# A change to a kernel

A Trainium2 kernel in Tile. Each change is traced through the code before it is run; then its result is given, and at the end why.

## The inputs

The reference program's inputs, by name, type and shape:

~~~text
x: float32 [12500, 256]
src: int32 [200000]
dst: int32 [200000]
edge_weight: float32 [200000]
L0_gnn_W: float32 [256, 256]
L0_gnn_b: float32 [256]
L0_gnn_W1: float32 [256, 256]
L0_gnn_b1: float32 [256]
L0_gnn_W2: float32 [256, 256]
L0_gnn_b2: float32 [256]
L0_mix_w_qkv: float32 [256, 768]
L0_mix_b_qkv: float32 [768]
L0_mix_kln_g: float32 [32]
L0_mix_kln_b: float32 [32]
L0_mix_vln_g: float32 [32]
L0_mix_vln_b: float32 [32]
L0_mix_w1: float32 [256, 256]
L0_mix_b1: float32 [256]
L0_mix_w2: float32 [256, 256]
L0_mix_b2: float32 [256]
L0_ffn_gamma: float32 [256]
L0_ffn_beta: float32 [256]
L0_ffn_Wr: float32 [256, 8]
L0_ffn_br: float32 [8]
L0_ffn_W1: float32 [8, 256, 512]
L0_ffn_b1: float32 [8, 512]
L0_ffn_W2: float32 [8, 512, 256]
L0_ffn_b2: float32 [8, 256]
~~~

## The kernel

This version passes the check below. Parts that the changes do not touch are left out, as marked.

~~~python
import numpy as np
import concourse.bass as bass
import concourse.tile as tile
from concourse import mybir
F32 = mybir.dt.float32
I32 = mybir.dt.int32
BF = mybir.dt.bfloat16
FR = mybir.dt.float32r
AF = mybir.ActivationFunctionType
OP = mybir.AluOpType
AX = mybir.AxisListType
N = 12500
D = 256
E = 200000
NB = 98
NP = NB * 128
NR = NP + 256
LAST = N - (NB - 1) * 128
T = 1563
TP = E - (T - 1) * 128
GT = 4
NG = (T + GT - 1) // GT
NZ = 4
EPS = 1e-5
HEADS, HC = 8, 32
NE = 8
H = 512
CAP = NP + 256
NS = NE * CAP
PW = D + 1 + NE
BB = 7
NBB = NB // BB
BW = D + NE
PRE = 2
LA = 4
STAGES = (4, 6, 8, 10, 12, NBB)
KS = [(2 * a * BB * 128 - NE * 255) // 256 for a in STAGES[:-1]] + [(2 * N + NE * 255) // 256]
ND = 3
NX = 3
WAIT = 9
SK = 2
W2AT = 5
RATE = 1.5
LN_ = 8
DR, DA = 112, 16
LF = 1.1
OB = 5
LQ = 4
DQ = 5
LAG = 7
def nodes(b):
    return LAST if b == NB - 1 else 128
def build(tc, nc, d):
    from contextlib import ExitStack
    PSUM, DRAM = bass.MemoryType.PSUM, bass.MemoryType.DRAM
    ve, ac, gp, pe, sp = nc.vector, nc.scalar, nc.gpsimd, nc.tensor, nc.sync
    out = d['out']
    es = ExitStack()
    with es:
        es.enter_context(tc.manual_schedule(engines={mybir.EngineType.SP}))
        cst = es.enter_context(tc.tile_pool(name="cst", bufs=1))
        dr = es.enter_context(tc.tile_pool(name="dr", bufs=1, space=DRAM))
        xnt = dr.tile([NR, D], F32, name="xnt")
        dvt = dr.tile([NR, 1], F32, name="dvt")
        clt = dr.tile([T, 128], I32, name="clt")
        rwt = dr.tile([T, 128], F32, name="rwt")
        zt = [dr.tile([NR, D], F32, name=f"zt{k}") for k in range(NZ)]
        bst = dr.tile([NP, BW], F32, name="bst")
        xTt = dr.tile([128, 2, NP], F32, name="xTt")
        w1t = dr.tile([NE * 128, 2 * H + 4], F32, name="w1t")
        slots = dr.tile([NS + 256, PW], F32, name="slots")
        b2t = dr.tile([3, NE * D], BF, name="b2t")
        def ct(shape, name, dt=F32):
            return cst.tile(shape, dt, name=name)
        e12 = ExitStack()
        c12 = e12.enter_context(tc.tile_pool(name="c12", bufs=1))
        low = c12.tile([128, 128], F32, name="low")
        bdm = c12.tile([128, 128], F32, name="bdm")
        hd4 = c12.tile([128, 4], F32, name="hd4")
        sums = c12.tile([128, 2, 2], F32, name="sums")
        zer = c12.tile([128, D], F32, name="zer")
# ... lines 82 to 90 left out
        with tc.tile_pool(name="ini", bufs=1) as ini:
            ti = ini.tile([128, 128], I32, name="ti")
            gp.iota(ti, pattern=[[1, 128]], base=0, channel_multiplier=0)
            ve.tensor_copy(iot, ti)
            pi = ini.tile([128, 1], I32, name="pi")
            gp.iota(pi, pattern=[[0, 1]], base=0, channel_multiplier=1)
            ve.tensor_copy(pid, pi)
            hf = ini.tile([128, 128], F32, name="hf")
            hp = ini.tile([128, 1], F32, name="hp")
            ve.tensor_single_scalar(ti, ti, 5, op=OP.logical_shift_right)
            ve.tensor_single_scalar(pi, pi, 5, op=OP.logical_shift_right)
            ve.tensor_copy(hf, ti)
            ve.tensor_copy(hp, pi)
            ve.tensor_scalar(out=bdm, in0=hf, scalar1=hp, scalar2=None, op0=OP.is_equal)
            ve.tensor_scalar(out=hd4, in0=iot[:, 0:4], scalar1=hp, scalar2=None, op0=OP.is_equal)
        ve.tensor_scalar(out=idn, in0=iot, scalar1=pid, scalar2=None, op0=OP.is_equal)
        ve.tensor_scalar(out=low, in0=iot, scalar1=pid, scalar2=None, op0=OP.is_le)
        ve.tensor_scalar(out=upb, in0=iot, scalar1=pid, scalar2=None, op0=OP.is_gt)
# ... lines 109 to 112 left out
        ve.tensor_scalar(out=im8, in0=io8, scalar1=-8.0, scalar2=None, op0=OP.add)
        ve.tensor_scalar(out=spare, in0=pid, scalar1=float(NP), scalar2=None, op0=OP.add)
# ... lines 115 to 117 left out
        onf = c12.tile([128, 128], F32, name="onf")
# ... lines 119 to 121 left out
        ve.tensor_single_scalar(vld, pid, float(LAST), op=OP.is_lt)
        ve.tensor_scalar(out=tok, in0=iot[:, 0:NB], scalar1=128.0, scalar2=pid, op0=OP.mult, op1=OP.add)
# ... lines 124 to 131 left out
        with e12:
            edg = e12.enter_context(tc.tile_pool(name="edg", bufs=1))
            ed = edg.tile([128, 3, T], F32, name="ed")
            rel = edg.tile([128, T], F32, name="rel")
            bsi = edg.tile([1, NG], I32, name="bsi")
            fl = edg.tile([1, 1], I32, name="fl")
# ... lines 138 to 142 left out
def rsqrt(nc, pool, out, a, shape):
    ve = nc.vector
    r = pool.tile(shape, F32, name="rsq_r")
    q = pool.tile(shape, F32, name="rsq_q")
    nc.scalar.activation(out=r, in_=a, func=AF.Sqrt)
    ve.reciprocal(r, r)
    ve.tensor_tensor(out=q, in0=r, in1=r, op=OP.mult)
    ve.tensor_tensor(out=q, in0=q, in1=a, op=OP.mult)
    ve.tensor_scalar(out=q, in0=q, scalar1=-0.5, scalar2=1.5, op0=OP.mult, op1=OP.add)
    ve.tensor_tensor(out=out, in0=r, in1=q, op=OP.mult)
def rsqrt_bits(nc, pool, out, a, shape):
    ve = nc.vector
    y = pool.tile(shape, F32, name="rsb_y")
    h = pool.tile(shape, F32, name="rsb_h")
    q = pool.tile(shape, F32, name="rsb_q")
    yi = y.bitcast(I32)
    ve.tensor_single_scalar(yi, a.bitcast(I32), 1, op=OP.logical_shift_right)
    ve.tensor_scalar(out=yi, in0=yi, scalar1=-1.0, scalar2=float(0x5f3759df), op0=OP.mult, op1=OP.add)
    ve.tensor_single_scalar(h, a, -0.5, op=OP.mult)
    for k in range(3):
        ve.tensor_tensor(out=q, in0=y, in1=h, op=OP.mult)
        ve.tensor_tensor(out=q, in0=q, in1=y, op=OP.mult)
        ve.scalar_tensor_tensor(out=out if k == 2 else y, in0=q, scalar=1.5, in1=y, op0=OP.add, op1=OP.mult)
def outside(ve, pool, rel):
    of = pool.tile([128, T], F32, name="of", bufs=1)
    o2 = pool.tile([128, T], F32, name="o2", bufs=1)
    ve.tensor_single_scalar(of, rel, 0.0, op=OP.is_lt)
    ve.tensor_single_scalar(o2, rel, 128.0, op=OP.is_ge)
    ve.tensor_tensor(out=of, in0=of, in1=o2, op=OP.add)
    ve.memset(of[TP:, T - 1:T], 0.0)
    return of
class V:
    def __init__(self, m):
        self.__dict__.update(m)
def phase1(m):
    v = V(m)
    tc, nc, d = v.tc, v.nc, v.d
    ve, ac, gp, pe, sp = v.ve, v.ac, v.gp, v.pe, v.sp
# ... lines 181 to 185 left out
    with tc.tile_pool(name="p1c", bufs=1) as pc, tc.tile_pool(name="p1", bufs=3) as p1, \
            tc.tile_pool(name="p1s", bufs=3) as p1s, tc.tile_pool(name="p1x", bufs=3) as p1x, \
            tc.tile_pool(name="ldp", bufs=2, space=v.PSUM) as ldp, \
            tc.tile_pool(name="p1p", bufs=2, space=v.PSUM) as pp, tc.tile_pool(name="p1d", bufs=1, space=v.PSUM) as pd, late:
        ld = early.enter_context(tc.tile_pool(name="ld", bufs=1))
        full = rest - 1
        e0, e1 = nf * 128 * 128, (T - 1) * 128
        a = ld.tile([128, 3, nf + 1, 128], F32, name="a")
        ai = ld.tile([128, 2, nf + 1, 128], I32, name="ai")
        def edge_load(k):
            t = a[:, 2] if k == 2 else ai[:, k]
            s = d[("src", "dst", "edge_weight")[k]]
            sp.dma_start(t[:, :nf], s[0:e0].rearrange("(c t p) -> t c p", t=128, p=128))
            sp.dma_start(t[:full, nf], s[e0:e1].rearrange("(t p) -> t p", p=128))
            sp.dma_start(t[full:rest, nf, 0:TP], s[e1:E].rearrange("(t p) -> t p", p=TP))
        def edge_turn(k):
            if k < 2:
                ve.tensor_copy(a[:, k], ai[:, k])
            for c0 in range(0, nf + 1, 4):
                pt = ldp.tile([128, 4, 128], F32, name="pt")
                w = 0
                for c in range(c0, min(c0 + 4, nf + 1)):
                    n = 128 if c < nf else rest
                    pe.transpose(pt[:, c - c0, :n], a[:n, k, c], v.idn[:n, :n])
                    w += n
                ac.activation(out=ed[:, k, c0 * 128:c0 * 128 + w], in_=pt.rearrange("p c e -> p (c e)")[:, :w], func=AF.Copy)
# ... lines 212 to 219 left out
        lo = pc.tile([128, T], F32, name="lo")
        da = pc.tile([128, T], BF, name="da")
        db = pc.tile([128, T], BF, name="db")
        ve.tensor_copy(ri, ed[:, 0])
        ve.tensor_single_scalar(ri, ri, 4, op=OP.logical_shift_right)
        ve.tensor_single_scalar(qi, ri, 9363, op=OP.mult)
        ve.tensor_single_scalar(qi, qi, 16, op=OP.logical_shift_right)
        ve.scalar_tensor_tensor(out=lo, in0=qi, scalar=-float(DR), in1=ed[:, 0], op0=OP.mult, op1=OP.add)
        ve.tensor_single_scalar(ri, qi, 9363, op=OP.mult)
        ve.tensor_single_scalar(ri, ri, 16, op=OP.logical_shift_right)
        ve.tensor_copy(da, ri)
        ve.scalar_tensor_tensor(out=db, in0=ri, scalar=-7.0, in1=qi, op0=OP.mult, op1=OP.add)
        nq = LQ * LN_
        ka = pc.tile([128, DA, nq], BF, name="ka")
        ve.tensor_copy(ka, v.iot[:, :DA, None].to_broadcast([128, DA, nq]))
        deg = pd.tile([DR, DR], F32, name="deg")
        def edge_columns():
            edge_turn(1)
        def edge_tables():
            sp.dma_start(v.clt[0:nf * 128].rearrange("(c t) p -> t c p", t=128), ai[:, 1, :nf])
            sp.dma_start(v.clt[nf * 128:], ai[:rest, 1, nf])
            sp.dma_start(v.rwt[0:nf * 128].rearrange("(c t) p -> t c p", t=128), a[:, 0, :nf])
            sp.dma_start(v.rwt[nf * 128:], a[:rest, 0, nf])
        def windows():
            fr = p1s.tile([128, 128], F32, name="fr", bufs=1)
            ve.tensor_scalar(out=fr, in0=v.iot, scalar1=0.0, scalar2=v.pid, op0=OP.mult, op1=OP.add)
            ve.tensor_single_scalar(fr, fr, 0.0, op=OP.is_equal)
            pb = ldp.tile([128, NG], F32, name="pb", bufs=1)
            pe.matmul(pb, fr, ed[:, 1, 0:T:GT], start=True, stop=True)
            bs = p1s.tile([128, NG], F32, name="bs", bufs=1)
# ... lines 250 to 259 left out
        def strays():
            of = outside(ve, late.pool, rel)
            mx = p1s.tile([128, 1], F32, name="mx", bufs=1)
            ve.tensor_reduce(out=mx, in_=of, axis=AX.X, op=OP.max)
            pm = ldp.tile([128, NG], F32, name="pb", bufs=1)[:, 0:1]
            pe.matmul(pm, v.onf, mx, start=True, stop=True)
            ve.tensor_copy(v.fl, pm[0:1])
        def zeros(i):
            zb = v.zer[:, None, :]
            rows = slice(i * BB * 128, (i + 1) * BB * 128)
            for t in v.zt:
                sp.dma_start(t[rows].rearrange("(k p) f -> p k f", p=128), zb.to_broadcast([128, BB, D]))
            if i == NBB - 1:
                for t in [v.xnt, v.out] + v.zt:
                    sp.dma_start(t[NP:].rearrange("(k p) f -> p k f", p=128), zb.to_broadcast([128, 2, D]))
                sp.dma_start(v.dvt[NP:].rearrange("(k p) o -> p (k o)", p=128), v.zer[:, 0:2])
        def change():
            early.close()
            late.pool = late.enter_context(tc.tile_pool(name="p1y", bufs=2))
        st = {}
        def ln_load(i):
            x = p1x.tile([128, BB, D], F32, name="x")
            if i == NBB - 1:
                ve.memset(x[:, BB - 1], 0.0)
                sp.dma_start(x[:, :BB - 1], d['x'][i * BB * 128:(NB - 1) * 128].rearrange("(b p) f -> p b f", p=128))
                sp.dma_start(x[:LAST, BB - 1], d['x'][(NB - 1) * 128:N])
            else:
                sp.dma_start(x, d['x'][i * BB * 128:(i + 1) * BB * 128].rearrange("(b p) f -> p b f", p=128))
            st[i] = dict(x=x)
            zeros(i)
        def ln_sum(i):
            s = st[i]
            s['sm'] = p1s.tile([128, BB], F32, name="sm")
            s['nm'] = p1s.tile([128, BB], F32, name="nm")
            s['sq'] = p1s.tile([128, BB], F32, name="sq")
            s['nb'] = p1s.tile([128, BB], F32, name="nb")
            for j in range(BB):
                jk = p1s.tile([128, D], F32, name="jk")
                ac.activation(out=jk, in_=s['x'][:, j], func=AF.Identity, accum_out=s['sm'][:, j:j + 1])
            ve.tensor_single_scalar(s['nm'], s['sm'], -1.0 / D, op=OP.mult)
            ve.tensor_single_scalar(v.mu[:, i * BB:(i + 1) * BB], s['sm'], 1.0 / D, op=OP.mult)
        def ln_sq(i):
            s = st[i]
            for j in range(BB):
                jk = p1s.tile([128, D], F32, name="jk")
                ac.activation(out=jk, in_=s['x'][:, j], func=AF.Square, bias=s['nm'][:, j:j + 1],
                              accum_out=s['sq'][:, j:j + 1])
            r = v.rs[:, i * BB:(i + 1) * BB]
            ve.tensor_scalar(out=s['sq'], in0=s['sq'], scalar1=1.0 / D, scalar2=EPS, op0=OP.mult, op1=OP.add)
            rsqrt(nc, p1s, r, s['sq'], [128, BB])
            ve.tensor_tensor(out=s['nb'], in0=s['nm'], in1=r, op=OP.mult)
        def ln_out(i):
# ... lines 312 to 317 left out
            xT = late.pool.tile([128, 2, BB * 128], F32, name="xT")
            for j in range(BB):
                pt = pp.tile([128, 2, 128], F32, name="pt")
# ... lines 321 to 335 left out
        for q in range(nd):
            t0 = q * LN_
            n = min(LN_, T - t0)
            if q % LQ == 0:
                n4 = min(nq, T - t0)
                oa = p1.tile([128, DA, nq], BF, name="oa", bufs=2)
                ob = p1.tile([128, 7, nq], BF, name="ob", bufs=2)
                wb = p1.tile([128, nq, 7], F32, name="wb", bufs=2)
# ... lines 344 to 349 left out
            ol = p1.tile([128, LN_, DR], F32, name="ol", bufs=OB)
            ow = p1.tile([128, LN_, DA, 7], F32, name="ow", bufs=OB)
            (ve if q % DQ == DQ - 1 else gp).tensor_tensor(
                out=ow[:, :n], in0=oa[:, :, r0:r0 + n].rearrange("p a n -> p n a")[:, :, :, None].to_broadcast([128, n, DA, 7]),
                in1=wb[:, r0:r0 + n, None, :].to_broadcast([128, n, DA, 7]), op=OP.mult)
# ... lines 355 to 367 left out
        dg = pc.tile([DR, DR], F32, name="dg")
        mk = pc.tile([DR, DR], F32, name="mk")
        ve.tensor_single_scalar(dg, deg, 1.0, op=OP.add)
        ve.tensor_single_scalar(mk, dg, 0.0, op=OP.is_gt)
        ve.tensor_single_scalar(dg, dg, 1.1754944e-38, op=OP.max)
        rsqrt(nc, pc, dg, dg, [DR, DR])
        ve.tensor_tensor(out=dg, in0=dg, in1=mk, op=OP.mult)
        pt = pp.tile([128, 2, 128], F32, name="pt")
        pe.transpose(pt[:DR, 0, :DR], dg, v.idn[:DR, :DR])
        dT = pc.tile([DR, DR], F32, name="dT")
# ... lines 378 to 381 left out
        db_ = pc.tile([NB, 128], F32, name="db_")
        sp.dma_start(db_, v.dvt[0:NP].rearrange("(b p) o -> b (p o)", p=128))
        pt = pp.tile([128, 2, 128], F32, name="pt")
        pe.transpose(pt[:, 0, :NB], db_, v.idn[:NB, :NB])
        ve.tensor_copy(v.dinv, pt[:, 0, :NB])
class Once:
    def __init__(self, pool):
        self.pool = pool
    def tile(self, shape, dt, name):
        n = int(np.prod(shape[1:]))
        tag = next(k for k in (8, 128, 512, 1028) if n <= k)
        return self.pool.tile(shape, dt, name=name, tag=f"o{tag}_{dt}", bufs={8: 12, 128: 4, 512: 4, 1028: 1}[tag])
class Prep:
    def __init__(self, m):
        self.__dict__.update(m)
    def col(self, t, src):
        self.ac.dma_start(t, src.rearrange("(c p) -> p c", p=128))
    def wide(self, t, src):
        self.ac.dma_start(t, src.rearrange("(c p) f -> p c f", p=128))
    def ps(self, shape):
        return self.wps.tile([128, 512], F32, name="w")[:shape[0], :shape[1]]
    def transposed(self, dst, src):
        for c in range(2):
            w = self.ps([128, 256])
            for q in range(2):
                self.pe.transpose(w[:, q * 128:(q + 1) * 128], src[:, q, c * 128:(c + 1) * 128], self.idn)
            self.ve.tensor_copy(dst[:, c], w)
    def split3(self, name, row, n, r3=None):
        if r3 is None:
            r3 = self.wt.tile([3, n], BF, name=name)
        r = row
        for k in range(3):
            p = self.rows.tile([1, n], BF, name="sp", tag="row", bufs=3)
            self.ve.tensor_copy(p, r)
            self.ac.dma_start(r3[k:k + 1], p)
            if k < 2:
                f = self.rows.tile([1, n], F32, name="sf", tag="row", bufs=3)
                self.ve.tensor_copy(f, p)
                r2 = self.rows.tile([1, n], F32, name="sr", tag="row", bufs=3)
                self.ve.tensor_tensor(out=r2, in0=r, in1=f, op=OP.subtract)
                r = r2
        return r3
    def centred(self, dst, src, p):
        for k in range(2):
            part = src[:, :, HC * (k + 1):HC * (k + 2)]
            s = self.tmp.tile([128, HEADS], F32, name="cs")
            self.ve.tensor_reduce(out=s[:p], in_=part, axis=AX.X, op=OP.add)
            self.ve.tensor_single_scalar(s[:p], s[:p], 1.0 / HC, op=OP.mult)
            self.ve.tensor_tensor(out=dst[:, k], in0=part, in1=s[:p, :, None].to_broadcast([p, HEADS, HC]),
                                  op=OP.subtract)
    def kv_weights(self):
        d, ve = self.d, self.ve
        self.wqkv = self.wt.tile([128, 2, 3 * D], F32, name="wqkv")
        self.wide(self.wqkv, d['L0_mix_w_qkv'])
        self.wkv = self.wt.tile([128, 2, 2 * D], F32, name="wkv")
# ... lines 437 to 439 left out
        br = self.rows.tile([1, 3 * D], F32, name="br")
        self.ac.dma_start(br, d['L0_mix_b_qkv'].rearrange("(o f) -> o f", o=1))
        bk = self.rows.tile([1, 2 * D], F32, name="bk")
        self.centred(bk.rearrange("p (k h x) -> p k h x", k=2, h=HEADS), br.rearrange("p (h x) -> p h x", h=HEADS), 1)
        self.bkv3 = self.split3("bkv3", bk, 2 * D)
        self.acc = self.aps.tile([128, 2, 136], F32, name="acc")
    def kv_block(self, b):
        ac, pe = self.ac, self.pe
        n = nodes(b)
        j = b % BB
        if j == 0:
            self.xk = self.tmp.tile([128, 2, BB * 128], F32, name="xk")
            ac.dma_start(self.xk, self.xTt[:, :, b * 128:(b + BB) * 128])
            self.kr = self.tmp.tile([128, BB, 2 * D], F32, name="kr", tag="t14")
            self.ks = self.tmp.tile([128, BB, 4, 4], F32, name="ks")
# ... lines 455 to 461 left out
        q = self.tmp.tile([128, 512], F32, name="q")
        ac.activation(out=q[:n], in_=pk[:n], func=AF.Square)
        self.ve.tensor_reduce(out=self.ks[:n, j].rearrange("p c h -> p (c h)"),
                              in_=q[:n].rearrange("p (h x) -> p h x", x=HC), axis=AX.X, op=OP.add)
        ac.activation(out=self.kr[:n, j], in_=pk[:n], func=AF.Copy)
    def kv_norm(self):
        ve = self.ve
        s = self.ks
        f = s.rearrange("p b c h -> p (b c h)")
        ve.tensor_scalar(out=f, in0=f, scalar1=1.0 / HC, scalar2=EPS, op0=OP.mult, op1=OP.add)
        rsqrt(self.nc, self.tmp, f, f, [128, BB * 16])
        rr = self.tmp.tile([128, BB, 2, 4], F32, name="rr")
        ve.tensor_tensor(out=rr, in0=s[:, :, 0:2], in1=s[:, :, 2:4], op=OP.mult)
        kn = self.tmp.tile([128, BB, 2, 132], F32, name="kn", tag="t7")
# ... lines 476 to 481 left out
    def kv_sum(self, b, kr, kn, s):
        pe = self.pe
        n = nodes(b)
        j = b % BB
        for c in range(2):
            pe.matmul(self.acc[:, c, 0:132], kr[:n, j, D + c * 128:D + (c + 1) * 128], kn[:n, j, c],
                      start=(b == 0 and c == 0), stop=False, skip_group_check=True)
            pe.matmul(self.acc[:, c, 132:136], kr[:n, j, c * 128:(c + 1) * 128], s[:n, j, c], start=False,
                      stop=(b == NB - 1 and c == 1), skip_group_check=True)
    def kv_batch(self, i):
        if i:
            prev = self.kv_norm()
        for j in range(BB):
            if i:
                self.kv_sum((i - 1) * BB + j, *prev)
            if i < NBB:
                self.kv_block(i * BB + j)
            yield
    def mix_weights(self):
        d, ve, pe = self.d, self.ve, self.pe
        t = self.once
        A = t.tile([128, 2, 136], F32, name="A")
        ve.tensor_copy(A, self.acc)
        for c in range(2):
            for o in (128, 132):
                u4 = t.tile([128, 4], F32, name="u4")
                ve.scalar_tensor_tensor(out=u4, in0=A[:, c, o:o + 4], scalar=1.0, in1=self.hd4, op0=OP.mult, op1=OP.mult,
                                        accum_out=self.sums[:, c, o // 4 - 32:o // 4 - 31])
        g = self.wt.tile([128, 4, HC], F32, name="gk")
        h = self.wt.tile([128, 4, HC], F32, name="hk")
        self.ac.dma_start(g, d['L0_mix_kln_g'][None, None, :].to_broadcast([128, 4, HC]))
        self.ac.dma_start(h, d['L0_mix_kln_b'][None, None, :].to_broadcast([128, 4, HC]))
        gv = t.tile([128, 1], F32, name="gv")
        bv = t.tile([128, 1], F32, name="bv")
# ... lines 516 to 520 left out
        bq = t.tile([128, 2], F32, name="bq")
# ... lines 522 to 525 left out
        w1 = self.wt.tile([128, 2, D], F32, name="mw1")
        self.wide(w1, d['L0_mix_w1'])
        b1 = t.tile([128, 2], F32, name="mb1")
        self.col(b1, d['L0_mix_b1'])
        wq = t.tile([128, 2, D], F32, name="wq")
        wqT = t.tile([128, 2, D], F32, name="wqT")
# ... lines 532 to 535 left out
        P = t.tile([128, 2, D], F32, name="P")
        for c in range(2):
            sm = t.tile([128, 128], F32, name="sm")
# ... lines 539 to 541 left out
            G = t.tile([128, 128], F32, name="G")
            u = t.tile([128, 128], F32, name="u")
            sv = t.tile([128, 1], F32, name="sv")
# ... lines 545 to 554 left out
        self.M = self.wt.tile([128, 2, D], F32, name="M")
# ... lines 556 to 560 left out
        self.mc = self.wt.tile([128, 2], F32, name="mc")
# ... lines 562 to 566 left out
    def node_weights(self):
        d, ve, pe = self.d, self.ve, self.pe
        t = self.once
        self.gam = self.wt.tile([128, 2], F32, name="gam")
        self.bet = self.wt.tile([128, 2], F32, name="bet")
        self.col(self.gam, d['L0_ffn_gamma'])
        self.col(self.bet, d['L0_ffn_beta'])
        wr = t.tile([128, 2, NE], F32, name="wr")
        self.wide(wr, d['L0_ffn_Wr'])
        rb = t.tile([128, NE], F32, name="rb")
# ... lines 577 to 584 left out
        for c in range(2):
            bb = t.tile([128, 128], F32, name="bb")
            ve.tensor_scalar(out=bb, in0=self.onf, scalar1=self.bet[:, c:c + 1], scalar2=None, op0=OP.mult)
            pe.matmul(w, bb, wr[:, c], start=(c == 0), stop=(c == 1))
        ve.tensor_tensor(out=self.cbc, in0=w, in1=rb, op=OP.add)
        wa = t.tile([128, 2, D], F32, name="wa")
        wb = t.tile([128, 2, D], F32, name="wb")
        waT = t.tile([128, 2, D], F32, name="waT")
# ... lines 593 to 600 left out
        b0 = t.tile([128, 2], F32, name="gb0")
        b1 = t.tile([128, 2], F32, name="gb1")
        self.col(b0, d['L0_gnn_b'])
        self.col(b1, d['L0_gnn_b1'])
        for j in range(2):
            w = self.ps([128, 1])
            for c in range(2):
                pe.matmul(w, wb[:, c, j * 128:(j + 1) * 128], b0[:, c:c + 1], start=(c == 0), stop=(c == 1))
            ve.tensor_tensor(out=self.bg[:, j:j + 1], in0=w, in1=b1[:, j:j + 1], op=OP.add)
        self.mw2 = self.wt.tile([128, 2, BW], F32, name="mw2")
        for dst, name in ((self.w2e, 'L0_gnn_W2'), (self.mw2, 'L0_mix_w2')):
            w2 = t.tile([128, 2, D], F32, name="w2")
            w2T = t.tile([128, 2, D], F32, name="w2T")
            self.wide(w2, d[name])
            self.transposed(w2T, w2)
            for i in range(2):
                w = self.ps([128, NE])
                for c in range(2):
                    pe.matmul(w, w2T[:, c, i * 128:(i + 1) * 128], self.wrp[:, c], start=(c == 0), stop=(c == 1))
                ve.tensor_copy(dst[:, i, D:], w)
                ve.tensor_copy(dst[:, i, 0:D], w2[:, i])
        self.sc = self.wt.tile([128, 3, NB], F32, name="sc")
        ve.tensor_single_scalar(self.sc[:, 0], self.rs, 1.0, op=OP.add)
        ve.scalar_tensor_tensor(out=self.sc[:, 1], in0=self.mu, scalar=-1.0, in1=self.rs, op0=OP.mult, op1=OP.mult)
        ve.reciprocal(self.sc[:, 2], self.rs)
        ve.tensor_single_scalar(self.sc[:, 2], self.sc[:, 2], 1.0, op=OP.add)
        self.ms = self.wt.tile([128, NB, NE], F32, name="ms")
        ve.tensor_tensor(out=self.ms, in0=self.mu[:, :, None].to_broadcast([128, NB, NE]),
                         in1=self.sbc[:, None, :].to_broadcast([128, NB, NE]), op=OP.mult)
        rr = t.tile([1, BW], F32, name="rr")
        r2 = t.tile([1, D], F32, name="r2")
        self.ac.dma_start(rr[:, 0:D], d['L0_gnn_b2'][None, :])
        self.ac.dma_start(r2, d['L0_mix_b2'][None, :])
        ve.tensor_tensor(out=rr[:, 0:D], in0=rr[:, 0:D], in1=r2, op=OP.add)
        c0 = t.tile([128, 2], F32, name="c0")
        c1 = t.tile([128, 2], F32, name="c1")
        self.col(c0, d['L0_gnn_b2'])
        self.col(c1, d['L0_mix_b2'])
        ve.tensor_tensor(out=c0, in0=c0, in1=c1, op=OP.add)
# ... lines 640 to 644 left out
    def expert_weights(self, e):
        d, ve, pe = self.d, self.ve, self.pe
        t = self.once
        o = t.tile([128, 2 * H + 4], F32, name="eo")
        w1 = o[:, 0:2 * H].rearrange("p (c f) -> p c f", c=2)
        self.wide(w1, d['L0_ffn_W1'][e])
        b1 = t.tile([128, 4], F32, name="eb1")
        self.col(b1, d['L0_ffn_b1'][e])
        w = self.ps([128, 4])
        for j in range(4):
            for c in range(2):
                pe.matmul(w[:, j:j + 1], w1[:, c, j * 128:(j + 1) * 128], self.bet[:, c:c + 1], start=(c == 0), stop=(c == 1))
        ve.tensor_tensor(out=o[:, 2 * H:], in0=w, in1=b1, op=OP.add)
        for c in range(2):
            ve.tensor_scalar(out=w1[:, c], in0=w1[:, c], scalar1=self.gam[:, c:c + 1], scalar2=None, op0=OP.mult)
        self.ac.dma_start(self.w1t[e * 128:(e + 1) * 128], o)
        b2 = t.tile([1, D], F32, name="eb2")
        self.ac.dma_start(b2, d['L0_ffn_b2'][e][None, :])
        self.split3(None, b2, D, self.b2t[:, e * D:(e + 1) * D])
    def mix_load(self, k):
        n = min(512, NP - k * 512)
        t2 = self.tmp.tile([128, 2, 1024], F32, name="t2", tag="t14")
# ... lines 667 to 679 left out
    def mix_hidden(self, k):
# ... lines 681 to 687 left out
        self.gT = self.tmp.tile([128, 2, 512], F32, name="gT", tag="t7")
# ... lines 689 to 694 left out
    def mix_block(self, b):
        ve, ac, pe = self.ve, self.ac, self.pe
# ... lines 697 to 705 left out
        xr = t.tile([128, D], F32, name="xr", bufs=3)
        ac.activation(out=xr, in_=self.xb[:, j], func=AF.Identity, scale=sc[:, 0, b:b + 1], bias=sc[:, 1, b:b + 1])
        o = t.tile([128, BW], F32, name="o", bufs=5)
        ve.tensor_tensor(out=o[:, 0:D], in0=w[:, 0:D], in1=xr, op=OP.add)
        ve.tensor_tensor(out=o[:, D:], in0=w[:, D:BW], in1=self.ms[:, b], op=OP.add)
        ve.scalar_tensor_tensor(out=o[:, D:], in0=w[:, BW:BW + NE], scalar=sc[:, 2, b:b + 1], in1=o[:, D:],
                                op0=OP.mult, op1=OP.add)
        self.ac.dma_start(self.bst[b * 128:(b + 1) * 128], o)
class Edges:
    def __init__(self, m):
        self.__dict__.update(m)
        self.G = {}
        self.e3 = self.e12.enter_context(self.tc.tile_pool(name="e3", bufs=LA + 1))
        self.e2 = self.e12.enter_context(self.tc.tile_pool(name="e2", bufs=3))
    @staticmethod
    def tiles(g):
        return range(g * GT, min(T, g * GT + GT))
    def load(self, g, scales=True):
        s = self.G[g] = {}
        n = len(self.tiles(g)) * 128
        s['r'] = r = self.sp.value_load(self.bsi[0:1, g:g + 1], min_val=0, max_val=N - 1)
        s['rb'] = self.e3.tile([128, GT * 128], F32, name="rb")
        s['xw'] = self.e3.tile([128, D], F32, name="xw")
        self.sp.dma_start(s['rb'][:, :n], self.rwt[g * GT:g * GT + n // 128].rearrange("(o t) p -> o (t p)", o=1)
                          .to_broadcast([128, n]))
        self.sp.dma_start(s['xw'], self.xnt[bass.ds(r, 128), :])
        if scales:
            self.load_scales(g)
    def load_scales(self, g):
        s = self.G[g]
        s['dw'] = self.e3.tile([128, 1], F32, name="dw")
        self.sp.dma_start(s['dw'], self.dvt[bass.ds(s['r'], 128), :])
    def onehots(self, g):
        ve, e2 = self.ve, self.e2
        s = self.G[g]
        s['oh'] = e2.tile([128, GT, 128], F32, name="oh")
        s['sm'] = e2.tile([128, GT, 128], F32, name="sm")
        cnt = e2.tile([128, GT], F32, name="cnt")
# ... lines 744 to 752 left out
        tt = e2.tile([128, GT], F32, name="tt")
        ve.scalar_tensor_tensor(out=tt[:, :n], in0=cnt[:, :n], scalar=1.0, in1=self.ed[:, 1, sl], op0=OP.is_gt, op1=OP.mult)
        s['ix'] = self.e3.tile([128, GT], I32, name="ix", bufs=8)
        ve.tensor_tensor(out=s['ix'][:, :n], in0=tt[:, :n], in1=self.ed[:, 0, sl], op=OP.add)
    def expand(self, g):
        s = self.G[g]
        n = len(self.tiles(g))
        pb = self.bps.tile([128, GT, 128], F32, name="pb")
        for j in range(n):
            self.pe.matmul(pb[:, j], s['oh'][:, j], s['sm'][:, j], start=True, stop=True)
        s['b'] = self.e2.tile([128, GT, 128], F32, name="b")
        self.ac.activation(out=s['b'][:, :n], in_=pb[:, :n], func=AF.Copy, scale=s['dw'])
    def send(self, g):
        s = self.G.pop(g)
        n = len(self.tiles(g))
        ms = self.e2.tile([128, GT, D], F32, name="ms")
        for j0 in range(0, n, 2):
            k = min(2, n - j0)
            pm = self.mps.tile([128, 2, D], F32, name="pm")
# ... lines 772 to 779 left out
def phase2(m):
    v = V(m)
    tc, eg = v.tc, v.eg
    with tc.tile_pool(name="wt", bufs=1) as wt, tc.tile_pool(name="mt", bufs=2) as tmp, tc.tile_pool(name="on", bufs=1) as on, \
            tc.tile_pool(name="bps", bufs=2, space=v.PSUM) as bps, tc.tile_pool(name="mps", bufs=2, space=v.PSUM) as mps, \
            tc.tile_pool(name="wps", bufs=3, space=v.PSUM) as wps, tc.tile_pool(name="aps", bufs=1, space=v.PSUM) as aps:
# ... lines 786 to 804 left out
        at = pos = 0
# ... lines 806 to 819 left out
def stragglers(m):
    v = V(m)
    tc, nc, d = v.tc, v.nc, v.d
    ve, ac, gp, pe, sp = v.ve, v.ac, v.gp, v.pe, v.sp
    with tc.tile_pool(name="sl", bufs=2) as sl, \
            tc.tile_pool(name="sps", bufs=2, space=v.PSUM) as sps:
        flag = nc.values_load(v.fl[0:1, 0:1], min_val=0, max_val=128)
        with tc.If(flag > 0):
            of = outside(ve, sl, v.rel)
            with tc.For_i(0, T, 1) as i:
                c3 = sl.tile([128, 3], F32, name="c3")
                ve.tensor_copy(c3, v.ed[:, :, bass.ds(i, 1)].rearrange("p k o -> p (k o)"))
                o1 = sl.tile([128, 1], F32, name="o1")
                ve.tensor_copy(o1, of[:, bass.ds(i, 1)])
                ci = sl.tile([128, 1], I32, name="ci")
                sp.dma_start(ci, v.clt[bass.ds(i, 1), :].rearrange("o p -> p o"))
                rb = sl.tile([128, 128], F32, name="rb1")
                sp.dma_start(rb, v.rwt[bass.ds(i, 1), :].to_broadcast([128, 128]))
                g = sl.tile([128, D], F32, name="g")
                dv = sl.tile([128, 1], F32, name="dv")
# ... lines 840 to 845 left out
                dm = sl.tile([128, 128], F32, name="dm")
                cn = sl.tile([128, 1], F32, name="cn")
# ... lines 848 to 850 left out
                tt = sl.tile([128, 1], F32, name="tt1")
                ve.scalar_tensor_tensor(out=tt, in0=cn, scalar=1.0, in1=c3[:, 1:2], op0=OP.is_gt, op1=OP.mult)
                ix = sl.tile([128, 1], I32, name="ix1")
                ve.tensor_tensor(out=ix, in0=tt, in1=c3[:, 0:1], op=OP.add)
                ps = sps.tile([128, D], F32, name="ps1")
                pe.matmul(ps, dm, g, start=True, stop=True)
                ms = sl.tile([128, D], F32, name="ms1")
                ac.activation(out=ms, in_=ps, func=AF.Copy)
                gp.indirect_dma_start(out=v.zt[0][:, :], out_offset=bass.IndirectOffsetOnAxis(ap=ix, axis=0),
                                      in_=ms, in_offset=None, compute_op=OP.add, bounds_check=NR - 1, oob_is_err=True)
def phase3(m):
    v = V(m)
    tc, nc, d = v.tc, v.nc, v.d
    ve, ac, gp, pe, sp = v.ve, v.ac, v.gp, v.pe, v.sp
    def stage(i):
        return next(p for p, n in enumerate(STAGES) if i < n)
    def apart(ins, *groups):
        for g in groups:
            tc.declare_no_dep(ins.ins, group=g, reason="other rows")
    def after(ins, done):
        for x in done:
            tc.add_manual_dep(ins.ins, x.name, mybir.DependencyInfo(mybir.DependencyClass.Sync, mybir.DependencyReason.DATA),
                              reason="rows of its stage")
# ... lines 874 to 876 left out
    with tc.tile_pool(name="r", bufs=1) as r, \
            tc.tile_pool(name="nl", bufs=ND) as nl, tc.tile_pool(name="nt", bufs=2) as nt, \
            tc.tile_pool(name="ns", bufs=2) as ns, tc.tile_pool(name="nq", bufs=1) as nq, \
            tc.tile_pool(name="fl", bufs=2) as fl, tc.tile_pool(name="ft", bufs=2) as ft, \
            tc.tile_pool(name="np1", bufs=1, space=v.PSUM) as np1, tc.tile_pool(name="np2", bufs=2, space=v.PSUM) as np2, \
            tc.tile_pool(name="fp1", bufs=1, space=v.PSUM) as fp1, \
            tc.manual_schedule(engines={mybir.EngineType.SP, mybir.EngineType.PE}):
        w2h = r.tile([128, NE, 4, D], FR, name="w2h")
        w2l = r.tile([128, NE, 4, D], FR, name="w2l")
        b23 = r.tile([3, NE * D], BF, name="b23")
        run = r.tile([128, NE], F32, name="run")
        rowb = r.tile([128, NE], F32, name="rowb")
        pw = r.tile([1, NE], I32, name="pw")
        def big(shape):
            w = fl.tile([128, 2 * H + 4], F32, name="w")[:, 0:int(np.prod(shape))]
            return w.rearrange("p (a b) -> p a b", b=shape[1])
        def pad_rows():
            p = fl.tile([128, 2, PW], F32, name="x")
            ve.memset(p, 0.0)
            for j in range(2):
                ve.tensor_single_scalar(p[:, j, D:D + 1], v.spare, float(j * 128), op=OP.add)
            return p
        def w2_load(e):
            w = big([4, D])
            sp.dma_start(w, d['L0_ffn_W2'][e].rearrange("(c p) f -> p c f", p=128))
            ve.tensor_copy(w2h[:, e], w)
            ve.tensor_tensor(out=w2l[:, e], in0=w, in1=w2h[:, e], op=OP.subtract)
        U, X = {}, {}
        def load(u):
            s = U[u] = {}
            rows = slice(u * 256, (u + 1) * 256)
            for k in range(NZ):
                s[k] = nl.tile([128, 2, D], F32, name=f"z{k}")
                sp.dma_start(s[k], v.zt[k][rows].rearrange("(b p) f -> p b f", p=128))
            s['xn'] = nl.tile([128, 2, D], F32, name="xn", bufs=NX)
            sp.dma_start(s['xn'], v.xnt[rows].rearrange("(b p) f -> p b f", p=128))
        def load_base(u):
            s = U[u]
            s['bs'] = nl.tile([128, 2, BW], F32, name="bs")
            sp.dma_start(s['bs'], v.bst[u * 256:(u + 1) * 256].rearrange("(b p) f -> p b f", p=128))
        def node_turn(u):
# ... lines 918 to 927 left out
            pz = np1.tile([128, 2, 2, 128], F32, name="pz")
# ... lines 929 to 931 left out
            s['zT'] = nt.tile([128, 2, 256], F32, name="zT", bufs=1)
            ac.activation(out=s['zT'], in_=pz.rearrange("p c j n -> p c (j n)"), func=AF.Copy)
        def node_hidden(u):
            s = U[u]
            ph = np1.tile([128, 2, 256], F32, name="nh")
            s['hT'] = nt.tile([128, 2, 256], F32, name="hT", bufs=SK - 1)
            for o in range(2):
                for c in range(2):
                    pe.matmul(ph[:, o], v.wg[:, c, o * 128:(o + 1) * 128], s['zT'][:, c], start=(c == 0), stop=(c == 1))
            for o in range(2):
                ac.activation(out=s['hT'][:, o], in_=ph[:, o], func=AF.Relu, bias=v.bg[:, o:o + 1])
        def node_out(u, j):
            s = U[u]
            i, k = divmod(u * 2 + j, BB)
            if k == 0:
                X[i] = dict(xe=ns.tile([128, BB, PW], F32, name="xe", bufs=3), mv=ns.tile([128, BB, 2], F32, name="mv"))
            x = X[i]
            px = np2.tile([128, BW], F32, name="px")
# ... lines 950 to 952 left out
            st = nt.tile([128, 6], F32, name="st")
# ... lines 954 to 957 left out
        def t(name, w=BB):
            return nq.tile([128, w], F32, name=name)
        def t8(name):
            return nq.tile([128, BB, NE], F32, name=name)
        def bc(a):
            return a[:, :, None].to_broadcast([128, BB, NE])
        def b8(a):
            return a[:, None, :].to_broadcast([128, BB, NE])
# ... lines 966 to 984 left out
        def choose(i):
# ... lines 986 to 988 left out
            for k in range(2):
                mk, eq, ik = t(f"mk{k}"), t8(f"eq{k}"), t(f"ik{k}")
                ok = ns.tile([128, BB, NE], F32, name=f"ok{k}")
# ... lines 992 to 1002 left out
            se = s['se'] = ns.tile([128, BB, NE], BF, name="se")
# ... lines 1004 to 1026 left out
        def normed(i, j):
            s = X[i]
            ac.activation(out=s['xe'][:, j, 0:D], in_=s['xe'][:, j, 0:D], func=AF.Identity, scale=s['rr'][:, j:j + 1],
                          bias=s['nb'][:, j:j + 1])
        def places(i):
            s = X[i]
            se = s['se']
            pp = np2.tile([128, 2, BB, NE], F32, name="pp", tag="px")
# ... lines 1035 to 1045 left out
            for k in range(2):
# ... lines 1047 to 1049 left out
                qi = ns.tile([128, BB], I32, name=f"qi{k}")
                ve.tensor_copy(qi, qs)
                s['qi'].append(qi)
        def dispatch(i, j):
            s = X[i]
            n = nodes(i * BB + j)
            for k in range(2):
                ins = gp.indirect_dma_start(out=v.slots[:, :],
                                            out_offset=bass.IndirectOffsetOnAxis(ap=s['qi'][k][:n, j:j + 1], axis=0),
                                            in_=s['xe'][:n, j], in_offset=None, bounds_check=NS - 1, oob_is_err=True)
                p = stage(i)
                apart(ins, "sent", *[f"load{q}" for q in range(p)])
                tc.add_to_no_dep_group("sent", ins.ins)
                tc.add_to_no_dep_group(f"sent{p}", ins.ins)
                sent[p].append(ins.ins)
# ... lines 1065 to 1085 left out
        P = {}
        taken = r.tile([128, NE], F32, name="taken")
        def table(p):
# ... lines 1089 to 1091 left out
            def t(x, w, dt=F32):
                return nq.tile([128, w], dt, name=x)
            def b3(a):
                return a[:, :, None].to_broadcast([128, n, NE])
            def b8(a):
                return a[:, None, :].to_broadcast([128, n, NE])
            ti = r.tile([1, 3, n], I32, name=f"ti{p}")
            ei = r.tile([128, n], F32, name=f"ei{p}")
# ... lines 1100 to 1122 left out
            ex, g8, rw = nq.tile([128, n, NE], F32, name="ex"), nq.tile([128, n, NE], F32, name="g8"), t("rw", n)
# ... lines 1124 to 1129 left out
            if last:
# ... lines 1131 to 1134 left out
                ve.tensor_tensor(out=rw, in0=rw, in1=tm, op=OP.add)
                ve.tensor_tensor(out=ei, in0=ei, in1=em, op=OP.subtract)
                ve.tensor_copy(pw, run[0:1])
            ve.tensor_copy(ti[:, 0], rw[0:1])
            ve.tensor_single_scalar(ti[:, 1], ei[0:1], 128.0, op=OP.mult)
            ve.tensor_copy(ti[:, 2], ei[0:1])
            for k in range(n):
                P[i0 + k] = dict(ti=ti, ei=ei, k=k, p=p)
        def pads():
            p = pad_rows()
            for e in range(NE):
                q = sp.value_load(pw[0:1, e:e + 1], min_val=0, max_val=NS - 256)
                ins = sp.dma_start(v.slots[bass.ds(q, 256), :].rearrange("(k p) f -> p k f", p=128), p)
                apart(ins, "sent", "pads", *[f"load{q}" for q in range(ns_ - 1)])
                tc.add_to_no_dep_group("pads", ins.ins)
                sent[-1].append(ins.ins)
        def fload(i):
            s = P[i]
            k = s['k']
            if k == 0 and s['p'] == ns_ - 1:
                pads()
            q = sp.value_load(s['ti'][0:1, 0, k:k + 1], min_val=0, max_val=NS)
            s['x'] = fl.tile([128, 2, PW], F32, name="x")
            ins = sp.dma_start(s['x'], v.slots[bass.ds(q, 256), :].rearrange("(k p) f -> p k f", p=128))
            p = s['p']
            apart(ins, *[f"sent{q}" for q in range(p + 1, ns_)])
            tc.add_to_no_dep_group(f"load{p}", ins.ins)
            if k == 0:
                after(ins, sent[p])
            q = sp.value_load(s['ti'][0:1, 1, k:k + 1], min_val=0, max_val=(NE - 1) * 128)
            s['w'] = fl.tile([128, 2 * H + 4], F32, name="w")
            sp.dma_start(s['w'], v.w1t[bass.ds(q, 128), :])
        def split(i, half):
            s = P[i]
            w = s['w'][:, 0:2 * H].rearrange("p (c k f) -> p c k f", c=2, k=2)[:, :, half]
            wh = s[f'wh{half}'] = ft.tile([128, 2, H // 2], FR, name="wh", bufs=3)
            wl = s[f'wl{half}'] = ft.tile([128, 2, H // 2], FR, name="wl", bufs=3)
            ve.tensor_copy(wh, w)
            ve.tensor_tensor(out=wl, in0=w, in1=wh, op=OP.subtract)
            if not half:
                s['b1'] = ft.tile([128, 4], F32, name="b1", bufs=3)
                ve.tensor_copy(s['b1'], s['w'][:, 2 * H:])
        def turn(i):
            s = P[i]
            pz = fp1.tile([128, 2, 2, 128], F32, name="fz")
            for j in range(2):
                for c in range(2):
                    pe.transpose(pz[:, c, j], s['x'][:, j, c * 128:(c + 1) * 128], v.idn)
            pz = pz.rearrange("p c j n -> p c (j n)")
            s['xh'] = ft.tile([128, 2, 256], FR, name="xh")
            s['xl'] = ft.tile([128, 2, 256], FR, name="xl")
            ac.activation(out=s['xh'], in_=pz, func=AF.Copy)
            ve.tensor_tensor(out=s['xl'], in0=pz, in1=s['xh'], op=OP.subtract)
            s['g'] = ft.tile([128, 2], F32, name="g")
            s['ix'] = fl.tile([128, 2], I32, name="ix", bufs=8)
            for j in range(2):
                jk = ft.tile([128, NE], F32, name="jk")
                ve.scalar_tensor_tensor(out=jk, in0=v.io8, scalar=s['ei'][:, s['k']:s['k'] + 1], in1=s['x'][:, j, D + 1:],
                                        op0=OP.is_equal, op1=OP.mult, accum_out=s['g'][:, j:j + 1])
            ve.tensor_copy(s['ix'], s['x'][:, :, D])
        def hidden(i, half):
            s = P[i]
            ph = fp1.tile([128, 2, 256], F32, name=f"ph{half}")
            h = ft.tile([128, 2, 256], F32, name="h")
            hh = s[f'hh{half}'] = ft.tile([128, 2, 256], FR, name="hh", bufs=3)
            hl = s[f'hl{half}'] = ft.tile([128, 2, 256], FR, name="hl", bufs=3)
            wh, wl = s[f'wh{half}'], s[f'wl{half}']
            for o in range(2):
                n = 0
                for c in range(2):
                    for w, x in ((wh, s['xh']), (wh, s['xl']), (wl, s['xh'])):
                        pe.matmul(ph[:, o], w[:, c, o * 128:(o + 1) * 128], x[:, c], start=(n == 0), stop=(n == 5))
                        n += 1
            for o in range(2):
                b = half * 2 + o
                ac.activation(out=hh[:, o], in_=ph[:, o], func=AF.Gelu, bias=s['b1'][:, b:b + 1])
                ac.activation(out=h[:, o], in_=ph[:, o], func=AF.Gelu, bias=s['b1'][:, b:b + 1])
            ve.tensor_tensor(out=hl, in0=h, in1=hh, op=OP.subtract)
        def result(i):
            s = P.pop(i)
            q = pe.value_load(s['ti'][0:1, 2, s['k']:s['k'] + 1], min_val=0, max_val=NE - 1)
            py = fp1.tile([128, 2, D], F32, name="py")
            wh = w2h.rearrange("p e c f -> p (e c f)")
            wl = w2l.rearrange("p e c f -> p (e c f)")
            y = fl.tile([128, 2, D], F32, name="y", bufs=3)
            for j in range(2):
                first = True
                n = slice(j * 128, (j + 1) * 128)
                for x, w in (('hh', wh), ('hh', wl), ('hl', wh)):
                    for o in range(4):
                        pe.matmul(py[:, j], s[f'{x}{o // 2}'][:, o % 2, n], w[:, bass.ds(q * (4 * D) + o * D, D)],
                                  start=first, stop=False)
                        first = False
                pe.matmul(py[:, j], v.on3, b23[:, bass.ds(q * D, D)], start=False, stop=True)
            prev = None
            for j in range(2):
                ac.activation(out=y[:, j], in_=py[:, j], func=AF.Copy, scale=s['g'][:, j:j + 1])
                ins = gp.indirect_dma_start(out=v.out[:, :], out_offset=bass.IndirectOffsetOnAxis(ap=s['ix'][:, j:j + 1], axis=0),
                                            in_=y[:, j], in_offset=None, compute_op=OP.add, bounds_check=NR - 1,
                                            oob_is_err=True)
# ... lines 1235 to 1243 left out
        def node_steps():
# ... lines 1245 to 1254 left out
            def advance():
                while routes:
                    i = next(routes[0], -1)
                    if i is None:
                        return None
                    routes.pop(0)
                    if i >= 0:
                        return i
            for u in range(nu + SK):
                if u >= SK:
# ... lines 1265 to 1286 left out
        def pair_steps():
# ... lines 1288 to 1290 left out
            split(0, 0)
            turn(0)
            yield
            for i in range(n + 1):
                if i < n:
                    split(i, 1)
# ... lines 1297 to 1305 left out
                if i + 1 < n:
                    split(i + 1, 0)
# ... lines 1308 to 1313 left out
        for i in node_steps():
            if i is not None and i >= 0 and i + 1 in STAGES:
                soon.append([WAIT, 3 * KS[stage(i)] - 5])
            if soon and soon[0][0] == 0:
# ... lines 1318 to 1321 left out
            while credit >= 1 and ready > done:
                next(pairs)
                credit -= 1
                done += 1
        for _ in pairs:
            pass
_INS = ['x', 'src', 'dst', 'edge_weight',
# ... lines 1329 to 1332 left out
def kernel(**inputs):
# ... lines 1334 to 1337 left out
    for name in _INS:
        a = np.ascontiguousarray(inputs[name])
        arrays[f"in_{name}"] = a
        d[name] = nc.dram_tensor(f"in_{name}", a.shape, mybir.dt.from_np(a.dtype), kind="ExternalInput").ap()
    d['out'] = nc.dram_tensor("out_0", (NR, D), F32, kind="ExternalOutput").ap()
    with tile.TileContext(nc) as tc:
        build(tc, nc, d)
    r = run_bass_kernel_spmd(nc, [arrays], core_ids=[0])
    return r.results[0]["out_0"][:N]
~~~

## The check

Each version is built for the chip and then run in the instruction-level simulator with its race detector on. The run must end, and the outputs must be finite and agree with the reference within bounds. A version can fail by a data race, a semaphore race, a deadlock, NaN or inf, wrong values, a read of memory that it has not written, or a refusal by the build. The simulator fills memory that was never written with NaN and refuses most reads of bytes that still belong to an earlier tile. Tile gives a tile its slot at its first write; tiles of one tag take their slots in the order in which the code first writes them, while other ready work may be reordered; a deadlock over slots is found when the kernel is built.

## Change 1, to the kernel above

~~~diff
--- before.py
+++ after.py
@@ -37,6 +37,7 @@
 KS = [(2 * a * BB * 128 - NE * 255) // 256 for a in STAGES[:-1]] + [(2 * N + NE * 255) // 256]
 ND = 3
 NX = 3
+NW = 2
 WAIT = 9
 SK = 2
 W2AT = 5
@@ -67,7 +68,8 @@
         zt = [dr.tile([NR, D], F32, name=f"zt{k}") for k in range(NZ)]
         bst = dr.tile([NP, BW], F32, name="bst")
         xTt = dr.tile([128, 2, NP], F32, name="xTt")
-        w1t = dr.tile([NE * 128, 2 * H + 4], F32, name="w1t")
+        w1t = dr.tile([NE * 128, 4 * H], F32, name="w1t")
+        b1t = dr.tile([NE * 128, 4], F32, name="b1t")
         slots = dr.tile([NS + 256, PW], F32, name="slots")
         b2t = dr.tile([3, NE * D], BF, name="b2t")
         def ct(shape, name, dt=F32):
@@ -389,8 +391,8 @@
         self.pool = pool
     def tile(self, shape, dt, name):
         n = int(np.prod(shape[1:]))
-        tag = next(k for k in (8, 128, 512, 1028) if n <= k)
-        return self.pool.tile(shape, dt, name=name, tag=f"o{tag}_{dt}", bufs={8: 12, 128: 4, 512: 4, 1028: 1}[tag])
+        tag = next(k for k in (8, 128, 512, 1024) if n <= k)
+        return self.pool.tile(shape, dt, name=name, tag=f"o{tag}_{dt}", bufs={8: 12, 128: 4, 512: 4, 1024: 1}[tag])
 class Prep:
     def __init__(self, m):
         self.__dict__.update(m)
@@ -645,8 +647,7 @@
     def expert_weights(self, e):
         d, ve, pe = self.d, self.ve, self.pe
         t = self.once
-        o = t.tile([128, 2 * H + 4], F32, name="eo")
-        w1 = o[:, 0:2 * H].rearrange("p (c f) -> p c f", c=2)
+        w1 = t.tile([128, 2, H], F32, name="ew1")
         self.wide(w1, d['L0_ffn_W1'][e])
         b1 = t.tile([128, 4], F32, name="eb1")
         self.col(b1, d['L0_ffn_b1'][e])
@@ -654,10 +655,16 @@
         for j in range(4):
             for c in range(2):
                 pe.matmul(w[:, j:j + 1], w1[:, c, j * 128:(j + 1) * 128], self.bet[:, c:c + 1], start=(c == 0), stop=(c == 1))
-        ve.tensor_tensor(out=o[:, 2 * H:], in0=w, in1=b1, op=OP.add)
+        ve.tensor_tensor(out=b1, in0=w, in1=b1, op=OP.add)
+        self.ac.dma_start(self.b1t[e * 128:(e + 1) * 128], b1)
         for c in range(2):
             ve.tensor_scalar(out=w1[:, c], in0=w1[:, c], scalar1=self.gam[:, c:c + 1], scalar2=None, op0=OP.mult)
-        self.ac.dma_start(self.w1t[e * 128:(e + 1) * 128], o)
+        wh = t.tile([128, 2, H], FR, name="ewh")
+        wl = t.tile([128, 2, H], FR, name="ewl")
+        ve.tensor_copy(wh, w1)
+        ve.tensor_tensor(out=wl, in0=w1, in1=wh, op=OP.subtract)
+        for k, x in enumerate((wh, wl)):
+            self.ac.dma_start(self.w1t[e * 128:(e + 1) * 128, k * 2 * H:(k + 1) * 2 * H], x.bitcast(F32).rearrange("p c f -> p (c f)"))
         b2 = t.tile([1, D], F32, name="eb2")
         self.ac.dma_start(b2, d['L0_ffn_b2'][e][None, :])
         self.split3(None, b2, D, self.b2t[:, e * D:(e + 1) * D])
@@ -888,8 +895,7 @@
         rowb = r.tile([128, NE], F32, name="rowb")
         pw = r.tile([1, NE], I32, name="pw")
         def big(shape):
-            w = fl.tile([128, 2 * H + 4], F32, name="w")[:, 0:int(np.prod(shape))]
-            return w.rearrange("p (a b) -> p a b", b=shape[1])
+            return fl.tile([128] + shape, F32, name="w2", bufs=1)
         def pad_rows():
             p = fl.tile([128, 2, PW], F32, name="x")
             ve.memset(p, 0.0)
@@ -1162,18 +1168,11 @@
             if k == 0:
                 after(ins, sent[p])
             q = sp.value_load(s['ti'][0:1, 1, k:k + 1], min_val=0, max_val=(NE - 1) * 128)
-            s['w'] = fl.tile([128, 2 * H + 4], F32, name="w")
-            sp.dma_start(s['w'], v.w1t[bass.ds(q, 128), :])
-        def split(i, half):
-            s = P[i]
-            w = s['w'][:, 0:2 * H].rearrange("p (c k f) -> p c k f", c=2, k=2)[:, :, half]
-            wh = s[f'wh{half}'] = ft.tile([128, 2, H // 2], FR, name="wh", bufs=3)
-            wl = s[f'wl{half}'] = ft.tile([128, 2, H // 2], FR, name="wl", bufs=3)
-            ve.tensor_copy(wh, w)
-            ve.tensor_tensor(out=wl, in0=w, in1=wh, op=OP.subtract)
-            if not half:
-                s['b1'] = ft.tile([128, 4], F32, name="b1", bufs=3)
-                ve.tensor_copy(s['b1'], s['w'][:, 2 * H:])
+            s['w'] = fl.tile([128, 2, 2, H], FR, name="w", bufs=NW)
+            qg = gp.value_load(s['ti'][0:1, 1, k:k + 1], min_val=0, max_val=(NE - 1) * 128)
+            gp.dma_start(s['w'].rearrange("p k c f -> p (k c f)"), v.w1t[bass.ds(qg, 128), :])
+            s['b1'] = fl.tile([128, 4], F32, name="b1", bufs=4)
+            sp.dma_start(s['b1'], v.b1t[bass.ds(q, 128), :])
         def turn(i):
             s = P[i]
             pz = fp1.tile([128, 2, 2, 128], F32, name="fz")
@@ -1198,7 +1197,7 @@
             h = ft.tile([128, 2, 256], F32, name="h")
             hh = s[f'hh{half}'] = ft.tile([128, 2, 256], FR, name="hh", bufs=3)
             hl = s[f'hl{half}'] = ft.tile([128, 2, 256], FR, name="hl", bufs=3)
-            wh, wl = s[f'wh{half}'], s[f'wl{half}']
+            wh, wl = (s['w'][:, k, :, half * 256:half * 256 + 256] for k in range(2))
             for o in range(2):
                 n = 0
                 for c in range(2):
@@ -1288,12 +1287,10 @@
             n = KS[-1]
             fload(0)
             fload(1)
-            split(0, 0)
             turn(0)
             yield
             for i in range(n + 1):
                 if i < n:
-                    split(i, 1)
                     hidden(i, 0)
                     yield
                 if i + 1 < n:
@@ -1303,8 +1300,6 @@
                     yield
                 if i + 2 < n:
                     fload(i + 2)
-                if i + 1 < n:
-                    split(i + 1, 0)
                 if i < n:
                     hidden(i, 1)
                     yield
~~~

### Trace

1. The diff, hunk by hunk.
   - Constants: adds `NW = 2`.
   - DRAM: `w1t` becomes [1024, 2048] F32; new `b1t` is [1024, 4] F32.
   - `Once.tile`: the largest size class goes from 1028 to 1024, with one buffer.
   - `expert_weights`: tile `eo` becomes `ew1` [128, 2, 512]. The bias sum goes into `b1` and then to `b1t`. New FR tiles `ewh` and `ewl` are stored in the two halves of `w1t`.
   - `big`: uses its own tag `w2`, one buffer, instead of tag `w`.
   - `fload`: `w` is FR [128, 2, 2, 512] with `bufs=NW`, loaded on the Pool queue through a new register `qg`; `b1` [128, 4] is loaded on SP. `split` is removed.
   - `hidden`: `wh` and `wl` are slices of `s['w']`.
   - `pair_steps`: the three `split` calls go.

2. Shapes of the DRAM tables. 4 * H = 2048 columns. The store for k=0 covers columns 0:1024 and for k=1 columns 1024:2048. Each source `x.bitcast(F32).rearrange("p c f -> p (c f)")` is [128, 1024]. For e=0 the rows are 0:128, for e=3 rows 384:512, for e=7 rows 896:1024. Every element of `w1t` is therefore written. `b1t` rows get four columns from `b1`, likewise complete.

3. `ve.tensor_tensor(out=b1, in0=w, in1=b1, op=OP.add)`: is it legal? `w` is in PSUM and `b1` in SBUF. The Trainium skill's PSUM page allows a VectorE instruction one PSUM tensor input, and there is only one here. Output and `in1` are the same access, element for element, at [128, 4]. That raises no overlap trouble, because the shift is zero. `b1` is written first by `self.col(b1, ...)`.

4. Size classes of `Once`. `ew1` has n = 2 * 512 = 1024, so its tag is `o1024` with F32. `eb1` has n = 4, class 8. `eb2` has n = 256, class 512. `ewh` and `ewl` each have n = 1024, so `next(...)` gives 1024. No printed tile needs more than 1024 now that `eo` is gone, so `next` finds a class for each of them.

5. Which slots do `ewh` and `ewl` take? The tag is `f"o{tag}_{dt}"`. Both are created with dt FR, so both have one and the same tag, `o1024_` followed by the FR name. It differs from the tag of `ew1`, whose dt is F32. The count is `{8: 12, 128: 4, 512: 4, 1024: 1}[tag]`, which is 1. The name argument does not enter the tag, so two live tiles share one slot.

6. First trip, e=0, on that slot. `ve.tensor_copy(wh, w1)` is the first write of `ewh`, and it takes slot 0, the only one. Next comes `ve.tensor_tensor(out=wl, in0=w1, in1=wh, op=OP.subtract)`. It is the first write of `ewl`, so it must obtain a slot of the same tag. Slot 0 becomes free only when every accessor of `ewh` has finished. Those accessors are the copy, this very subtract (through `in1=wh`), and the store of `wh` to `w1t` in the loop below. The subtract would therefore have to finish before it could be given its output slot.

7. Can reordering break that circle? Running the store of `ewh` early removes one accessor, but the subtract remains a reader of `ewh`. The subtract itself both needs the slot and holds it. No second slot exists, and no other instruction writes `ewl` first: the `for k, x in enumerate((wh, wl))` loop only reads it. Could another writer of the class intervene? The tag's only printed users are these two. The cycle is closed within one instruction and holds on every schedule, already at e=0.

8. Does `self.once` really hold this class? The line that constructs it lies in the omitted part of phase2. The calls `t.tile(shape, F32, name=...)` with neither tag nor bufs match `Once.tile`, and the diff changes 1028 to 1024 precisely where `eo` had 1028 columns. A bare pool named `on` with default tags would give each name its own slot, but then the hunk on `Once` would have no user in the printed code. The reading that `self.once` is a `Once` object stands.

9. The load of `w` in `fload`. `gp.dma_start` takes F32 in DRAM to an FR tile. The Trainium skill's DMA page says a float32r destination always casts and that a cast needs SWDGE from GpSimd; the load is on the Pool queue, so it is permitted. Shapes are [128, 2048] on both sides. The offset `qg` has a maximum of 7 * 128 = 896, and 896 + 128 = 1024 rows, within the table. `qg` is loaded on gp and used on gp, and `q` is still used on SP for `b1t`.

10. Slots of `w` in phase3. With NW = 2, w(0) and w(1) fill both slots. At i=0 the code reaches `fload(2)` before `hidden(0, 1)`, which still reads w(0). Does w(2) then deadlock? Its load waits for `hidden(0, 1)` on PE. Those matmuls need w(0), xh(0) and xl(0), all produced earlier, and nothing from w(2). Only SP and PE keep program order, and the waiting DMA is on gp, where other ready work may pass it. At a middle trip, i=50, w(52) waits on `hidden(50, 1)` in the same manner. On the last trips `i + 2 < n` stops the loads. The wait costs time but makes no cycle. `b1` has four slots, and its load on SP waits only on the ACT readers of four pairs earlier.

11. Values in `hidden`. `s['w'][:, k, :, half * 256:half * 256 + 256]` is [128, 2, 256]. k=0 is the high part and k=1 the low part, matching columns 0:1024 and 1024:2048 laid out (c f). For half=1, o=1, columns 384:512 of each c are used, the same columns as before. `s['b1']` is now written by the SP load, and both Gelu calls read it by that name.

12. `big([4, D])` gives a tile [128, 4, 256], the shape `w2_load` uses. The one buffer serialises the loads: each is read by a copy and a subtract, which write other tiles (`w2h`, `w2l`), so the slot is released. Phase3 space: `w` grows by 16384 - 8256 = 8128 bytes and `w2` adds 4096, while the old wh and wl rings give back 6 * 2048 = 12288. The pool total hardly moves. In phase2 the FR class adds about 4 KiB; the total cannot be formed from the printed lines.

13. Weighing. The phase3 ring, the cast load and the table layout close. The fault is in `expert_weights`: `ewl` cannot be given the sole slot of its tag until `ewh` is released, and the release waits for the instruction that first writes `ewl`. That is certain on every schedule and is found while the kernel is built, before any value exists. The forecast is a deadlock over slots; the remaining doubt is the unseen construction of `self.once`.

Verdict before the run: it deadlocks (chance of passing: 4 in 100).

### Result

The version deadlocked.

~~~text
DeadlockException: Deadlock detected!
Tile ew1_9701 (needed by I-9702, InstDMACopy from kernel.py::402) is waiting for a slot of tag 'o1024_dt.float32' of pool 'on' (bufs=1); all of that tag's slots are held by ew1_8070.
Tile ewl_8088 (needed by I-8090, InstTensorTensor from kernel.py::665) is waiting for a slot of tag 'o1024_dt.float32r' of pool 'on' (bufs=1); all of that tag's slots are held by ewh_8087.
Tile xk_10979 (needed by I-10980, InstDMACopy from kernel.py::454) is waiting for a slot of tag 'xk' (without tag= or offset=, a tile's tag is its name) of pool 'mt' (bufs=2); all of that tag's slots are held by xk_8759, xk_9948.
If the tiles on a line above must be live at the same time, raise bufs= for their tag or give some of them another tag.
  line 1338, in kernel: with tile.TileContext(nc) as tc:
~~~

## Trying a fix

Steps 5 to 7 found this fault. The message's `ewl_8088`, first written by I-8090 at line 665, waits for `ewh_8087` in `o1024_dt.float32r` of pool `on`, bufs=1. That subtract also reads `ew1_8070`, so `ew1_9701` waits behind it; the `xk_10979` line is likely downstream.

~~~diff
--- before.py
+++ after.py
@@ -661,9 +661,8 @@
             ve.tensor_scalar(out=w1[:, c], in0=w1[:, c], scalar1=self.gam[:, c:c + 1], scalar2=None, op0=OP.mult)
         wh = t.tile([128, 2, H], FR, name="ewh")
-        wl = t.tile([128, 2, H], FR, name="ewl")
         ve.tensor_copy(wh, w1)
-        ve.tensor_tensor(out=wl, in0=w1, in1=wh, op=OP.subtract)
-        for k, x in enumerate((wh, wl)):
-            self.ac.dma_start(self.w1t[e * 128:(e + 1) * 128, k * 2 * H:(k + 1) * 2 * H], x.bitcast(F32).rearrange("p c f -> p (c f)"))
+        ve.tensor_tensor(out=w1, in0=w1, in1=wh, op=OP.subtract)
+        for k, x in enumerate((wh.bitcast(F32), w1)):
+            self.ac.dma_start(self.w1t[e * 128:(e + 1) * 128, k * 2 * H:(k + 1) * 2 * H], x.rearrange("p c f -> p (c f)"))
         b2 = t.tile([1, D], F32, name="eb2")
         self.ac.dma_start(b2, d['L0_ffn_b2'][e][None, :])
~~~

The subtract now writes over `w1`, which already holds its slot, so each class of 1024 has one live tile and no circle. No space is added, where a second FR slot would cost 4096 bytes. The low part is stored unrounded in F32 and the casting load on Pool makes it FR, which can move only its last bits. Left over are the Pool loads with `NW = 2`, the free order of their registers, and the unseen phase2 space total. Chance of passing: 70 in 100.

The patched version passed the check.

The run confirms that the patch cures the fault for the check; the patched version was not run on a chip. The table layout and the casting load on Pool stay. Given up is the FR rounding of the low part before its store, now left to the load. `w1` also keeps its one slot until the low part's store has read it, so the next `ew1` waits for that store. That the `xk` line is downstream remains likely only.

## Why change 1 failed

The deciding rule is that a tag's tiles share its slots and a tile takes one at its first write. It comes from the check's text and the message; the tag and the count come from the code of `Once.tile`. Before the change, `split` made the two parts as `wh` and `wl` in pool `ft`, each a tag of its own with `bufs=3`, and the printed code put no FR tile through `Once`.

On a chip. The build stops while the instructions are being ordered, so no program exists and nothing reaches a chip.

The trace in hindsight. The forecast was right. Steps 5 and 6 decided it, and step 7 closed the escape by reordering. The result settles the doubt of step 8, which rested on the omitted construction of `self.once`: pool 'on' with these tags shows it is a `Once`. Step 12's sums recount correctly: 16384 - 8256 = 8128 and 6 * 2048 = 12288. Step 10's ring of `w` is not shown by the failing build, which stopped. The patched version keeps that load with `NW = 2` and passed, so the ring makes no deadlock, though the run does not show which order on gp was used.

To carry over. When a helper derives a tile's tag from its size and dtype, compute the tag and `bufs` for every new tile made through it. A one-slot tag deadlocks when a use of the tile that holds the slot cannot come before the first write of the next tile of that tag; here the use and the first write are one instruction.
